# A change to a kernel

A Trainium2 kernel in raw Bass. Each change is traced through the code before it is run; then its result is given, and at the end why.

## The inputs

From the reference program:

~~~python
kernel_name = 'mk_gnn_preln_d1_gnn_r8_1a4c0d'
_drawn_inputs = setup_inputs
def setup_inputs(seed: int=0):
    np.random.seed(seed)
    _w = jnp.asarray
    def _rec_inputs():
        import jax
        import jax.numpy as jnp
        _gk = jax.random.key(seed)
        x = -0.0005121 + 1.001 * jax.random.normal(jax.random.fold_in(_gk, 1), (6250, 64), jnp.float32)
        _s = jax.random.randint(jax.random.fold_in(_gk, 2), (100000,), 0, 6250, jnp.int32)
        _d = jax.random.randint(jax.random.fold_in(_gk, 3), (100000,), 0, 6250, jnp.int32)
        _loop = jnp.arange(6250, dtype=jnp.int32)
        src = jnp.concatenate([_s, _d, _loop])
        dst = jnp.concatenate([_d, _s, _loop])
        _o = jnp.argsort(dst, stable=True)
        src = src[_o]
        dst = dst[_o]
        edge_attr_64 = -8.16379e-05 + 0.999858 * jax.random.normal(jax.random.fold_in(_gk, 12), (206250, 64), jnp.float32)
        return (x, src, dst, edge_attr_64)
    x, src, dst, edge_attr_64 = _rec_inputs()
    def _L0_gnn_setup():
        import jax, jax.numpy as jnp
        import numpy as np
        N_NODES = 6250
        N_EDGES = 200000
        HID = 64
        key = jax.random.key(seed)
        ks = jax.random.split(key, 8)
        node_feat = jax.random.normal(ks[0], (N_NODES, HID), dtype=jnp.float32)
        edge_feat = jax.random.normal(ks[1], (N_EDGES, HID), dtype=jnp.float32)
        src = jax.random.randint(ks[2], (N_EDGES,), 0, N_NODES, dtype=jnp.int32)
        dst = jax.random.randint(ks[3], (N_EDGES,), 0, N_NODES, dtype=jnp.int32)
        s1 = 1.0 / np.sqrt(HID)
        s2 = 1.0 / np.sqrt(2 * HID)
        W1 = jax.random.uniform(ks[4], (HID, 2 * HID), jnp.float32, -s1, s1)
        b1 = jax.random.uniform(ks[5], (2 * HID,), jnp.float32, -s1, s1)
        W2 = jax.random.uniform(ks[6], (2 * HID, HID), jnp.float32, -s2, s2)
        b2 = jax.random.uniform(ks[7], (HID,), jnp.float32, -s2, s2)
        return {'node_feat': node_feat, 'edge_feat': edge_feat, 'src': src, 'dst': dst, 'W1': W1, 'b1': b1, 'W2': W2, 'b2': b2}
    _L0_gnn_all = _L0_gnn_setup()
    _L0_gnn_in = {k: v for k, v in _L0_gnn_all.items() if k in ('W1', 'b1', 'W2', 'b2')}
    del _L0_gnn_all
    return {'x': x, 'src': src, 'dst': dst, 'edge_attr_64': edge_attr_64, 'L0_gnn_W1': _L0_gnn_in['W1'], 'L0_gnn_b1': _L0_gnn_in['b1'], 'L0_gnn_W2': _L0_gnn_in['W2'], 'L0_gnn_b2': _L0_gnn_in['b2']}
def setup_inputs(seed=0):
    import zlib
    import numpy as np
    out = dict(_drawn_inputs(seed))
    spreads = {}
    factors = {'L0_gnn_b1': 7.07, 'L0_gnn_b2': 3.761}
    for name, (base, spread) in spreads.items():
        noise = np.random.default_rng([zlib.crc32(name.encode()), seed]).standard_normal(out[name].shape)
        drawn = base * np.exp(spread * noise) if base else spread * noise
        out[name] = jnp.asarray(drawn.astype(out[name].dtype))
    for name, factor in factors.items():
        out[name] = (out[name] * factor).astype(out[name].dtype)
    return out
~~~

## The kernel

This version passes the check below. Parts that the changes do not touch are left out, as marked.

~~~python
import numpy as np
import concourse.bass as bass
from concourse import mybir
from contextlib import ExitStack
def build_gnn_layer(nc, x, src, dst, edge, w1, b1, w2, b2, out):
    f32, i32, bf16 = mybir.dt.float32, mybir.dt.int32, mybir.dt.bfloat16
    ALU = mybir.AluOpType
    ACT = mybir.ActivationFunctionType
    AX = mybir.AxisListType
    P = 128
    N, F = x.shape
    E = dst.shape[0]
    HID = w1.shape[1]
    EPS = 1e-5
    NT = -(-N // P)
    NLAST = N - (NT - 1) * P
    SLOTS = 64
    LAST = NT // 2
    DTS = LAST + 1
    HALF = 56
    assert NT % 2 == 1 and 2 * HALF >= NLAST and HALF % 8 == 0
    ROWP, STEP = 125, 66
    PER = E // ROWP
    PR = PER // STEP
    ROWS = ROWP * PR
    assert ROWS * STEP == E
    CK, KK, W = 18, 2, 24
    CHUNK = P * KK
    RANGE = CK * CHUNK
    SLOT_EDGES = 4
    TILES_E = CK * KK
    BATCH = 32
    HI = 50
    FAR_NODE = -1.0
    def steps_of(j):
        return 16 if j < LAST else HALF // 8
    def step_index(j, u):
        return 16 * j + u
    def batches_of(j):
        return 4 if j < LAST else 2
    def batch_pairs(j, b):
        return BATCH if j < LAST or b == 0 else HALF - BATCH
    def batch_end(n):
        if n < 4 * LAST:
            return 4 * n + 3
        return 16 * LAST + (3 if n == 4 * LAST else HALF // 8 - 1)
    def tiles_in(j):
        return 2 if j < LAST else 1
    def share(number, first, last, turn):
        if not first <= turn <= last:
            return range(0)
        n, t = last - first + 1, turn - first
        return range(number * t // n, number * (t + 1) // n)
    h_dram = nc.dram_tensor("h_rows", (P * NT, F), f32, kind="Internal").ap()
    comb_dram = nc.dram_tensor("comb_rows", (E + SLOTS, 2), i32, kind="Internal").ap()
    ctx = ExitStack()
    with ctx:
        def sb(name, shape, dt=f32):
            return ctx.enter_context(nc.sbuf_tensor(name, shape, dt))
        def ps(name, shape, dt=f32):
            return ctx.enter_context(nc.psum_tensor(name, shape, dt))
        def sem(name):
            return ctx.enter_context(nc.semaphore(name))
# ... lines 64 to 68 left out
        edges = [sb(f"edges{b}", [P, CK, KK * F]) for b in range(SLOT_EDGES)]
        e_hot = [sb(f"e_hot{b}", [P, TILES_E, W]) for b in range(2)]
        lo_hot = [sb(f"lo_hot{b}", [P, BATCH, P], bf16) for b in range(2)]
        hi_hot = [sb(f"hi_hot{b}", [P, BATCH, HI], bf16) for b in range(2)]
# ... lines 73 to 151 left out
        turn_ps = ps("turn_ps", [P, 512])
# ... lines 153 to 159 left out
        SLICES = 2
        CUTS = [NT * s // SLICES for s in range(SLICES + 1)]
# ... lines 162 to 175 left out
        matched, turned, codes_made = sem("matched"), sem("turned"), sem("codes_made")
        hots_made, counted, copied = sem("hots_made"), sem("counted"), sem("copied")
        dst_rows_in = [sem("dst_rows_in0"), sem("dst_rows_in1")]
        rel_made, rel_turned, rel_copied, e_hots = sem("rel_made"), sem("rel_turned"), sem("rel_copied"), sem("e_hots")
        edges_in = [sem(f"edges_in{b}") for b in range(SLOT_EDGES)]
        edges_done, sums_done = sem("edges_done"), sem("sums_done")
        agg_copied, hid_made, relu_made = sem("agg_copied"), sem("hid_made"), sem("relu_made")
        rows_made, rows_added = sem("rows_made"), sem("rows_added")
# ... lines 184 to 186 left out
        def bc(ap, shape):
            return ap.to_broadcast(shape)
        with nc.Block() as block:
            def x_slice_dmas(s):
                return (CUTS[s] < NT - 1) + (CUTS[s + 1] == NT)
            @block.sync
            def _(sp):
# ... lines 194 to 200 left out
                for s in range(SLICES):
                    lo, hi = CUTS[s], CUTS[s + 1]
                    full = min(hi, NT - 1)
                    sp.dma_start(x_sb[:, lo:full, :],
                                 x[lo * P:full * P, :].rearrange("(t p) f -> p t f", p=P)).then_inc(x_in[s], 16)
# ... lines 206 to 218 left out
                def load_edges(t, first):
                    if t >= SLOT_EDGES:
                        sp.wait_ge(edges_done, t - SLOT_EDGES + 1)
                    for c in range(0, CK, CK // 2):
                        sp.dma_start(edges[t % SLOT_EDGES][:, c:c + CK // 2, :],
                                     edge[bass.ds(first + c * CHUNK, RANGE // 2), :].rearrange(
                                         "(c p k) f -> p c (k f)", p=P, k=KK)).then_inc(edges_in[t % SLOT_EDGES], 16)
                def load_dst_rows(j, h, first):
                    sp.dma_start(dst_rows[j % 2][h * CK:(h + 1) * CK, :],
                                 dst[bass.ds(first, RANGE)].rearrange("(c e) -> c e", e=CHUNK)
                                 ).then_inc(dst_rows_in[j % 2], 16)
                def store_rows(f):
                    sp.wait_ge(rows_added, f + 1)
                    if f < LAST:
                        sp.dma_start(out[2 * f * P:(2 * f + 2) * P, :].rearrange("(h p) f -> p h f", p=P),
                                     o_sb[f % 2][:, :, :]).then_inc(rows_out[f % 2], 16)
                    else:
                        sp.dma_start(out[2 * f * P:N, :], o_sb[f % 2][0:NLAST, 0, :]).then_inc(rows_out[f % 2], 16)
                sp.wait_ge(comb_made, 3)
                for j in range(DTS):
                    if j < LAST:
                        sp.wait_ge(r0_made, j + 1)
                        _, firsts = nc.values_load_multi_w_load_instructions(
                            r0_i[0:1, 2 * j:2 * j + 2], engines=[mybir.EngineType.SP], min_val=0, max_val=E - RANGE,
                            skip_runtime_bounds_check_because="held to the last range of edges")
                    else:
                        firsts = [E - RANGE]
                    if j >= 2:
                        sp.wait_ge(rel_made, j - 1)
                    for h in range(tiles_in(j)):
                        load_dst_rows(j, h, firsts[h])
                    for h in range(tiles_in(j)):
                        load_edges(2 * j + h, firsts[h])
                    if j == 1:
                        sp.wait_ge(h_made, SLICES)
                        sp.dma_start(h_dram.rearrange("(t p) f -> p t f", p=P), h_sb[:, :, :]).then_inc(h_out, 16)
                    if j >= 2:
                        store_rows(j - 2)
                store_rows(DTS - 2)
                store_rows(DTS - 1)
                sp.wait_ge(h_out, 16)
                sp.wait_ge(rows_out[0], 16 * (LAST // 2 + 1))
                sp.wait_ge(rows_out[1], 16 * ((LAST + 1) // 2))
            @block.scalar
            def _(act):
                comb4 = comb_sb.rearrange("p (e q) -> p e q", q=4)
                act.wait_ge(dst_in, 48)
                nc.scalar.copy(comb_sb.bitcast(f32).rearrange("p (e q) -> p e q", q=2)[:, :, 1],
                               dst_sb[:, 0:PER]).then_inc(comb_made, 1)
                act.wait_ge(split_made, 1)
                nc.scalar.copy(comb4[:, :, 1], hi_i).then_inc(comb_made, 1)
                act.wait_ge(split_made, 2)
                nc.scalar.copy(comb4[:, :, 0], lo_i).then_inc(comb_made, 1)
                for s in range(SLICES):
                    at = slice(CUTS[s], CUTS[s + 1])
                    act.wait_ge(mean_sub, s + 1)
                    nc.scalar.activation(sq_sb[:, at, :], h_sb[:, at, :], ACT.Square).then_inc(squared, 1)
                act.wait_ge(var_made, SLICES)
                nc.scalar.activation(std[:, :], var[:, :], ACT.Sqrt, bias=eps_col[:, 0:1],
                                     scale=1.0 / F).then_inc(std_made, 1)
                act.wait_ge(h_made, SLICES)
                nc.scalar.copy(h_parts[:, :, 0, :], h_sb[:, :, :]).then_inc(part_made, 1)
                def take_part(part):
                    act.wait_ge(rest_made, part)
                    nc.scalar.copy(h_parts[:, :, part, :], sq_sb).then_inc(part_made, 1)
                def take_codes(j):
                    act.wait_ge(turned, j + 1)
                    if j >= 2:
                        act.wait_ge(hots_made, 4 * (j - 1))
                    nc.scalar.copy(codes[j % 2][:, :, :, :],
                                   bc(codes_ps.rearrange("p (c i o) -> p c i o", c=2, o=1), [P, 2, P, 2])
                                   ).then_inc(codes_made, 1)
                def take_rel(j):
                    act.wait_ge(rel_turned, j + 1)
                    if j >= 2:
                        act.wait_ge(e_hots, 2 * (j - 1))
                    used = tiles_in(j) * CK
                    nc.scalar.copy(rel_sb[j % 2][:, :, :, :].rearrange("p h c k -> p k (h c)")[:, :, 0:used],
                                   rel_ps.rearrange("p (k r) -> p k r", k=KK)[:, :, 0:used]).then_inc(rel_copied, 1)
                def copy_agg(f):
                    act.wait_ge(sums_done, f + 1)
                    act.wait_ge(edges_done, min(2 * f + 2, NT))
                    if f >= 1:
                        act.wait_ge(hid_made, f)
                    cols = 2 * P if f < LAST else 2 * HALF
                    nc.scalar.copy(agg_sb[:, 0:cols], sum_ps[f % 2][:, 0:cols]).then_inc(agg_copied, 1)
                def relu(f):
                    act.wait_ge(hid_made, f + 1)
                    act.wait_ge(w_in, 80)
                    if f >= 1:
                        act.wait_ge(rows_made, f)
                    cols = 2 * P if f < LAST else 2 * HALF
                    nc.scalar.activation(hid_sb[:, 0:cols], hid_ps[:, 0:cols], ACT.Relu,
                                         bias=b1_col[:, 0:1]).then_inc(relu_made, 1)
                def copy_counts(j, u):
                    g = step_index(j, u)
                    act.wait_ge(counted, g + 1)
                    half = P if j < LAST else HALF
                    nc.scalar.copy(
                        counts[j % 2][:, :, 0:2 * half].rearrange("p s (h i) -> p h s i", h=2)[:, :, :, 8 * u:8 * u + 8],
                        count_ps[g % 2][:, :, 0:8 * NT].rearrange("p h (i s) -> p h s i", s=NT)).then_inc(copied, 1)
                take_codes(0)
                for j in range(DTS + 1):
                    f = j - 2
                    if f >= 0:
                        copy_agg(f)
                    for u in range(steps_of(j) if j < DTS else 0):
                        copy_counts(j, u)
                        if u == 0 and f >= 0:
                            relu(f)
                        if j == 0 and u == 3:
                            take_part(1)
                        if j == 0 and u == 10:
                            take_part(2)
                        if u == 6:
                            take_rel(j)
                        if u == 9 and j + 1 < DTS:
                            take_codes(j + 1)
                relu(DTS - 2)
                copy_agg(DTS - 1)
                relu(DTS - 1)
            @block.gpsimd
            def _(pool):
                steps = [0]
                def chain(instruction):
                    steps[0] += 1
                    instruction.then_inc(pool_step, 1)
                    pool.wait_ge(pool_step, steps[0])
                def table(ap, pattern, base, by_partition=0):
                    return nc.gpsimd.iota(ap, pattern, base=base, channel_multiplier=by_partition,
                                          allow_small_or_imprecise_dtypes=True)
                nc.gpsimd.memset(pad_sb[:, 0:1], 0.0)
                chain(nc.gpsimd.memset(pad_sb[:, 1:2], FAR_NODE))
                nc.gpsimd.memset(rp_f[:, :], float(E))
                nc.gpsimd.memset(r0_f[:, :], float(E - RANGE))
                nc.gpsimd.memset(ones_b[:, :], 1.0)
                table(iota_lo[:, :], [[1, P]], 0)
                chain(table(iota_hi[:, :], [[2, HI]], 0))
                pool.sem_inc(const_made, 1)
                nc.gpsimd.memset(ones[:, :], 1.0)
                table(iota_p[:, :], [[0, 1]], 0, 1)
                table(iota_w[:, :], [[1, W]], 0)
                table(low_raw[:, :], [[31, 5], [8, 4]], -8)
                chain(table(node_f[:, :], [[P, NT + 1]], 0, 1))
                nc.gpsimd.tensor_scalar(node_f[:, NT:NT + 1], node_f[:, NT:NT + 1], float(HALF - P), None, ALU.add)
                chain(nc.gpsimd.affine_select(out=wide[:, :], in_=ones[:, :], compare_op=ALU.is_equal, fill=0.0,
                                              base=P - 1, pattern=[[-1, 2 * P]], channel_multiplier=1))
                chain(nc.gpsimd.tensor_copy(ident_b[:, :], ident))
                pool.sem_inc(const_made, 1)
                def edge_tables():
                    last_shift = float(NLAST - (31 * 4 + 16))
                    nc.gpsimd.tensor_scalar(tile_base[:, :], iota_p[0:2 * CK, :], float(CK), None, ALU.is_ge)
                    nc.gpsimd.tensor_scalar(low_row[:, 0, :], low_raw[:, 0:CK], 0.0, float(P - W), ALU.max, ALU.min)
                    chain(nc.gpsimd.tensor_scalar(low_row[:, 1, :], low_raw[:, 0:CK], last_shift, 0.0, ALU.add, ALU.max))
                    nc.gpsimd.tensor_scalar(tile_base[:, :], tile_base[:, :], float(P), None, ALU.mult)
                    chain(nc.gpsimd.tensor_scalar(low_row[:, 1, :], low_row[:, 1, :], float(P - W), None, ALU.min))
                    for v in range(2):
                        last = nc.gpsimd.tensor_tensor(
                            win_tab[:, v, :, :],
                            bc(iota_w[:, :].rearrange("p (o w) -> p o w", o=1), [P, CK, W]),
                            bc(low_row[:, v, :].rearrange("p (c o) -> p c o", o=1), [P, CK, W]), ALU.add)
                    chain(last)
                    pool.sem_inc(const_made, 1)
                def gather_rows(j):
                    if j >= 2:
                        pool.wait_ge(below_made, j - 1)
                    for h in range(tiles_in(j)):
                        t = 2 * j + h
                        nc.gpsimd.indirect_dma_start(
                            out=g2[j % 2][:, h, :], out_offset=None, in_=dst.rearrange("(r e) -> r e", e=STEP),
                            in_offset=bass.IndirectOffsetOnAxis(ap=row_i[:, t:t + 1], axis=0)).then_inc(rows_in[j % 2], 16)
                def find_below(j):
                    n = tiles_in(j)
                    pool.wait_ge(rows_in[j % 2], 32 * (j // 2) + 16 * n)
                    if j >= 2:
                        pool.wait_ge(cnt_made, j - 1)
                    for h in range(n):
                        last = nc.gpsimd.tensor_scalar(below[j % 2][:, h, :], g2[j % 2][:, h, :],
                                                       node_f[:, 2 * j + h:2 * j + h + 1], None, ALU.is_lt)
                    last.then_inc(below_made, 1)
                def place_ranges(j):
                    n = tiles_in(j)
                    if j >= 2:
                        pool.wait_ge(ell_in[j % 2], 32 * (j // 2))
                    pool.wait_ge(rp_made, j + 1)
                    if j < LAST:
                        nc.gpsimd.tensor_scalar(r0_f[0:1, 2 * j:2 * j + n], rp_f[0:1, 2 * j:2 * j + n],
                                                float(E - RANGE), None, ALU.min).then_inc(r0_set, 1)
                    nc.gpsimd.tensor_copy(ell_idx[j % 2][:, 0:n], rp_f[:, 2 * j:2 * j + n]).then_inc(idx_made, 1)
                    if j < LAST:
                        pool.wait_ge(r0_set, j + 1)
                        nc.gpsimd.tensor_copy(r0_i[0:1, 2 * j:2 * j + n], r0_f[0:1, 2 * j:2 * j + n]).then_inc(r0_made, 1)
                    else:
                        pool.wait_ge(shift_made, 1)
                        nc.gpsimd.tensor_copy(ell_idx[j % 2][0:HALF, 1:2], shift_f[0:HALF, :]).then_inc(idx_made, 1)
                def gather_slots(j):
                    pool.wait_ge(idx_made, j + 1 + (j == LAST))
                    if j >= 2:
                        pool.wait_ge(turned, j - 1)
                    for h in range(2):
                        rows = HALF if j == LAST and h == 1 else P
                        nc.gpsimd.indirect_dma_start(
                            out=ell[j % 2][0:rows, h, :, :].rearrange("p s w -> p (s w)"), out_offset=None,
                            in_=comb_dram[:, :],
                            in_offset=bass.IndirectOffsetOnAxis(ap=ell_idx[j % 2][0:rows, h:h + 1], axis=0)
                        ).then_inc(ell_in[j % 2], 16)
                def make_rel(j):
                    n = tiles_in(j)
                    pool.wait_ge(dst_rows_in[j % 2], 32 * (j // 2) + 16 * n)
                    if j >= 2:
                        pool.wait_ge(rel_turned, j - 1)
                    nc.gpsimd.tensor_scalar(rel_rows[j % 2][0:n * CK, :], dst_rows[j % 2][0:n * CK, :],
                                            float(2 * j * P), tile_base[0:n * CK, 0:1],
                                            ALU.subtract, ALU.subtract).then_inc(rel_made, 1)
                def rest_of_h(part):
                    whole = h_sb[:, :, :] if part == 0 else sq_sb
                    pool.wait_ge(part_made, part + 1)
                    if part:
                        pool.wait_ge(rest_made, part)
                    nc.gpsimd.tensor_tensor(sq_sb, whole, h_parts[:, :, part, :], ALU.subtract).then_inc(rest_made, 1)
                pool.wait_ge(rows_made_idx, 1)
                gather_rows(0)
                for j in range(DTS):
                    if j + 1 < DTS:
                        gather_rows(j + 1)
                    find_below(j)
# ... lines 445 to 454 left out
                    if j == 2:
                        pool.wait_ge(w_in, 80)
                        nc.gpsimd.tensor_tensor(x_sb[:, :, :], x_sb[:, :, :],
                                                bc(b2_all[:, :].rearrange("p (o f) -> p o f", o=1), [P, NT, F]),
                                                ALU.add).then_inc(bias_added, 1)
                make_rel(DTS - 1)
            @block.vector
            def _(dve):
                steps = [0]
                def chain(instruction):
                    steps[0] += 1
                    instruction.then_inc(dve_step, 1)
                    dve.wait_ge(dve_step, steps[0])
                def per_node(ap, s):
                    count = CUTS[s + 1] - CUTS[s]
                    return bc(ap[:, CUTS[s]:CUTS[s + 1]].rearrange("p (t o) -> p t o", o=1), [P, count, F])
                def subtract_mean(s):
                    at = slice(CUTS[s], CUTS[s + 1])
                    dve.wait_ge(x_in[s], 16 * x_slice_dmas(s))
                    chain(nc.vector.tensor_reduce(mean[:, at], x_sb[:, at, :], AX.X, ALU.add))
                    chain(nc.vector.tensor_scalar(mean[:, at], mean[:, at], 1.0 / F, None, ALU.mult))
                    nc.vector.tensor_tensor(h_sb[:, at, :], x_sb[:, at, :], per_node(mean, s),
                                            ALU.subtract).then_inc(mean_sub, 1)
                def variance(s):
                    at = slice(CUTS[s], CUTS[s + 1])
                    dve.wait_ge(squared, s + 1)
                    nc.vector.tensor_reduce(var[:, at], sq_sb[:, at, :], AX.X, ALU.add).then_inc(var_made, 1)
                def normalize():
                    dve.wait_ge(std_made, 1)
                    chain(nc.vector.reciprocal(rstd[:, :], std[:, :]))
                    for s in range(SLICES):
                        part = h_sb[:, CUTS[s]:CUTS[s + 1], :]
                        nc.vector.scalar_tensor_tensor(out=part, in0=part, scalar=0.0, in1=per_node(rstd, s),
                                                       op0=ALU.max, op1=ALU.mult).then_inc(h_made, 1)
# ... lines 489 to 496 left out
                    def against(out_ap, table_ap, values, width, op):
                        return nc.vector.tensor_tensor(
                            out_ap.rearrange("p (k w) -> p k w", w=width),
                            bc(table_ap.rearrange("p (o w) -> p o w", o=1), [ROWP, PR, width]),
                            bc(values[:, :, :], [ROWP, PR, width]), op)
# ... lines 502 to 504 left out
                def split_src():
                    dve.wait_ge(src_in, 16)
                    nc.vector.tensor_scalar(hi_i, src_sb, 7, 1, ALU.logical_shift_right,
                                            ALU.logical_shift_left).then_inc(split_made, 1)
                    nc.vector.tensor_scalar(lo_i, src_sb, P - 1, None, ALU.bitwise_and).then_inc(split_made, 1)
                def take_rows():
                    dve.wait_ge(rows_found, 1)
                    chain(nc.vector.tensor_scalar(row_base[:, :], row_ps, -1.0, 0.0, ALU.add, ALU.max))
                    nc.vector.tensor_copy(row_i[:, :], row_base[:, :]).then_inc(rows_made_idx, 1)
                    dve.wait_ge(rows_made_idx, 1)
                    chain(nc.vector.tensor_scalar(row_base[:, :], row_base[:, :], float(STEP), None, ALU.mult))
                def count_below(j):
                    n = tiles_in(j)
                    dve.wait_ge(below_made, j + 1)
                    nc.vector.tensor_reduce(cnt[j % 2][:, 0:n], below[j % 2][:, 0:n, :], AX.X, ALU.add).then_inc(cnt_made, 1)
                def set_pointers(j):
                    n = tiles_in(j)
                    dve.wait_ge(cnt_made, j + 1)
                    nc.vector.tensor_tensor(rp_f[:, 2 * j:2 * j + n], cnt[j % 2][:, 0:n], row_base[:, 2 * j:2 * j + n],
                                            ALU.add).then_inc(rp_made, 1)
                def match(j):
# ... lines 526 to 528 left out
                    words = ell[j % 2][:, :, :, :].rearrange("p h s w -> p (h s w)")
                    nodes, his = words.bitcast(f32)[:, 1::2], words.bitcast(bf16)[:, 1::4]
                    for h in range(2):
                        at = slice(h * SLOTS, (h + 1) * SLOTS)
                        col = 2 * j + h
                        last = nc.vector.scalar_tensor_tensor(out=hi_m[j % 2][:, at], in0=nodes[:, at],
                                                              scalar=node_f[:, col:col + 1], in1=his[:, at],
                                                              op0=ALU.not_equal, op1=ALU.add)
                    last.then_inc(matched, 1)
                def hots(j, b):
                    n = 4 * j + b
# ... lines 540 to 544 left out
                    def one(out_ap, table_ap, which, width):
                        return nc.vector.tensor_tensor(
                            out_ap.rearrange("p i (a t) -> p i a t", t=2),
                            bc(table_ap.rearrange("p (o a t) -> p o a t", o=1, t=2), [P, pairs, width // 2, 2]),
                            bc(codes[j % 2][:, which, first:first + pairs, :].rearrange("p i (o t) -> p i o t", o=1),
                               [P, pairs, width // 2, 2]), ALU.is_equal)
                    one(lo_hot[n % 2][:, 0:pairs, :], iota_lo[:, :], 0, P)
                    one(hi_hot[n % 2][:, 0:pairs, :], iota_hi[:, :], 1, HI).then_inc(hots_made, 1)
                def edge_hots(m, h):
                    dve.wait_ge(rel_copied, m + 1)
                    t = 2 * m + h
                    if m >= 1:
                        dve.wait_ge(edges_done, t - 1)
                    nc.vector.tensor_tensor(
                        e_hot[h][:, :, :].rearrange("p (c k) w -> p c k w", k=KK),
                        bc(win_tab[:, m // LAST, :, :].rearrange("p c (o w) -> p c o w", o=1), [P, CK, KK, W]),
                        bc(rel_sb[m % 2][:, h, :, :].rearrange("p c (k o) -> p c k o", o=1), [P, CK, KK, W]),
                        ALU.is_equal).then_inc(e_hots, 1)
                def add_rows(f):
                    n = tiles_in(f)
                    dve.wait_ge(rows_made, f + 1)
                    if f == 0:
                        dve.wait_ge(bias_added, 1)
                    if f >= 2:
                        dve.wait_ge(rows_out[f % 2], 16 * (f // 2))
                    nc.vector.tensor_tensor(o_sb[f % 2][:, 0:n, :],
                                            out_ps[:, 0:n * F].rearrange("p (h f) -> p h f", f=F),
                                            x_sb[:, 2 * f:2 * f + n, :], ALU.add).then_inc(rows_added, 1)
                def limits():
                    nc.vector.memset(far_t[:, 0:1], float(SLOTS))
                    nc.vector.memset(far_t[:, 5:6], 0.0)
                    for v in range(2):
                        nc.vector.tensor_scalar(far_c[:, v, 0, :], low_row[:, v, :], float(W - 1), iota_p[:, 0:1],
                                                ALU.add, ALU.is_lt)
                        last = nc.vector.tensor_scalar(far_c[:, v, 1, :], low_row[:, v, :], iota_p[:, 0:1], None, ALU.is_le)
                    chain(last)
                    chain(nc.vector.tensor_reduce(far_t[:, 1:5], far_c[:, :, :, :], AX.X, ALU.add))
                    nc.vector.tensor_scalar(far_t[:, 1:5:2], far_t[:, 1:5:2], -float(CHUNK), None, ALU.mult)
                    chain(nc.vector.tensor_scalar(far_t[:, 2:5:2], far_t[:, 2:5:2], float(CHUNK), None, ALU.mult))
                def how_far():
                    dve.wait_ge(far_found, 1)
                    dve.wait_ge(h_out, 16)
                    nc.vector.memset(far_w[:, :], 0.0)
                    chain(nc.vector.tensor_tensor(out_of_order, dst_sb[:, 0:PER], dst_sb[:, 1:PER + 1], ALU.is_gt))
                    nc.vector.tensor_reduce(far_w[0:ROWP, 5:6], out_of_order, AX.X, ALU.max)
                    nc.vector.tensor_tensor(far_d[:, 0, :], next_ps, rp_f[:, 0:NT], ALU.subtract)
                    chain(nc.vector.tensor_tensor(far_d[:, 1, :], base_ps, rp_f[:, 0:NT], ALU.subtract))
                    chain(nc.vector.tensor_tensor(far_d[:, 2, :], far_d[:, 0, :], far_d[:, 1, :], ALU.subtract))
                    nc.vector.tensor_reduce(far_w[:, 0:1], far_d[:, 0, :], AX.X, ALU.max)
                    nc.vector.tensor_reduce(far_w[:, 1:3], far_d[:, 1:3, 0:NT - 1], AX.X, ALU.max)
                    chain(nc.vector.tensor_copy(far_w[:, 3:5], far_d[:, 1:3, NT - 1]))
                    chain(nc.vector.tensor_tensor(far_w[:, :], far_w[:, :], far_t[:, :], ALU.subtract))
                    nc.vector.tensor_reduce(worst[:, :], far_w[:, :], AX.X, ALU.max).then_inc(worst_made, 1)
                def make_flag():
                    dve.wait_ge(worst_turned, 1)
                    chain(nc.vector.tensor_reduce(flag_f[:, :], worst_ps[0:1, :], AX.X, ALU.max))
                    chain(nc.vector.tensor_scalar(flag_f[:, :], flag_f[:, :], 0.0, 1.0, ALU.max, ALU.min))
                    nc.vector.tensor_copy(flag_i[:, :], flag_f[:, :]).then_inc(flag_made, 1)
                nc.vector.memset(x_sb[:, NT - 1, :], 0.0).then_inc(x_zero, 1)
                nc.vector.memset(eps_col[:, :], EPS)
                find_rows()
                split_src()
                take_rows()
                for s in range(SLICES):
                    subtract_mean(s)
                count_below(0)
                set_pointers(0)
                for s in range(SLICES):
                    variance(s)
                normalize()
                count_below(1)
                set_pointers(1)
                match(0)
                dve.wait_ge(const_made, 3)
                for j in range(DTS):
                    for b in range(batches_of(j)):
                        hots(j, b)
                        if b == 0 and j >= 1:
                            edge_hots(j - 1, 0)
                        if b == 1 and j >= 1:
                            edge_hots(j - 1, 1)
                        if b == 1 and j + 1 < DTS:
                            match(j + 1)
                        if b == 1 and j >= 2:
                            add_rows(j - 2)
                        if b == 3 and j == LAST - 2:
                            dve.wait_ge(shifted, 1)
                            nc.vector.tensor_copy(shift_f[0:P - HALF, :], shift_ps[0:P - HALF, :]).then_inc(shift_made, 1)
                        if b == (2 if j + 2 < LAST else 0) and j + 2 < DTS:
                            count_below(j + 2)
                        if b == (3 if j + 2 < LAST else 1) and j + 2 < DTS:
                            set_pointers(j + 2)
                edge_hots(DTS - 1, 0)
                limits()
                how_far()
                add_rows(DTS - 2)
                make_flag()
                add_rows(DTS - 1)
            @block.tensor
            def _(pe):
                pe.wait_ge(first_made, 1)
                for k in range(PR):
                    nc.tensor.matmul(row_ps, l_hot[:, k * P:(k + 1) * P], a_eq[:, k * NT:(k + 1) * NT],
                                     start=(k == 0), stop=False, skip_group_check=True)
                for k in range(PR):
                    last = nc.tensor.matmul(row_ps, ones_b[0:ROWP, :], a_lt[:, k * NT:(k + 1) * NT],
                                            start=False, stop=(k == PR - 1), skip_group_check=True)
                last.then_inc(rows_found, 1)
                pe.wait_ge(const_made, 2)
                def turn_codes(j):
                    pe.wait_ge(matched, j + 1)
                    if j >= 1:
                        pe.wait_ge(codes_made, j)
                    los = ell[j % 2][:, :, :, :].rearrange("p h s w -> p (h s w)").bitcast(bf16)[:, 0::4]
                    nc.tensor.transpose(codes_ps[:, 0:P], los, ident_b[:, :])
                    nc.tensor.transpose(codes_ps[:, P:2 * P], hi_m[j % 2][:, :], ident_b[:, :]).then_inc(turned, 1)
                def turn_rel(j):
                    n = tiles_in(j) * CK
                    pe.wait_ge(rel_made, j + 1)
                    if j >= 1:
                        pe.wait_ge(rel_copied, j)
                    if j == LAST - 1:
                        pe.wait_ge(shift_made, 1)
                    for k in range(KK):
                        last = nc.tensor.transpose(rel_ps[:, k * 2 * CK:k * 2 * CK + n],
                                                   rel_rows[j % 2][0:n, k:CHUNK:KK], ident[0:n, 0:n])
                    last.then_inc(rel_turned, 1)
                def count(j, u):
                    g = step_index(j, u)
                    n = 4 * j + u // 4
                    if u % 4 == 0:
                        pe.wait_ge(hots_made, n + 1)
                    if g >= 2:
                        pe.wait_ge(copied, g - 1)
                    for i in range(8):
                        at = u % 4 * 8 + i
                        for h in range(2):
                            rows = slice(h * SLOTS, (h + 1) * SLOTS)
                            last = nc.tensor.matmul(count_ps[g % 2][:, h, i * NT:(i + 1) * NT],
                                                    lo_hot[n % 2][rows, at, :], hi_hot[n % 2][rows, at, 0:NT],
                                                    start=True, stop=True)
                    last.then_inc(counted, 1)
                def sums(m, his):
                    cols = 2 * P if m < LAST else 2 * HALF
                    parts = h_parts[:, :, :, :].rearrange("p s a f -> p s (a f)")
                    for s in his:
                        if s == 0:
                            nc.tensor.matmul(sum_ps[m % 2][:, 0:cols], parts[:, s, 0:2 * F],
                                             counts[m % 2][:, s, 0:cols], start=True, stop=False,
                                             skip_group_check=True)
                        for a in range(2 if s == 0 else 0, 3):
                            half = slice((3 * s + a) % 2 * F, (3 * s + a) % 2 * F + F)
                            last = nc.tensor.matmul(sum_ps[m % 2][half, 0:cols], parts[:, s, a * F:(a + 1) * F],
                                                    counts[m % 2][:, s, 0:cols], start=False, stop=False,
                                                    skip_group_check=True)
                    return last
                def edge_sums(m, h, tiles):
                    t = 2 * m + h
                    for i in tiles:
                        c, k = i // KK, i % KK
                        if i == 0:
                            pe.wait_ge(edges_in[t % SLOT_EDGES], 32 * (t // SLOT_EDGES + 1))
                            pe.wait_ge(e_hots, t + 1)
                        low = h * P + lows[m // LAST][c]
                        half = slice(k * F, (k + 1) * F)
                        last = nc.tensor.matmul(sum_ps[m % 2][half, low:low + W],
                                                edges[t % SLOT_EDGES][:, c, k * F:(k + 1) * F], e_hot[h][:, i, :],
                                                start=False, stop=False, skip_group_check=True)
                        if i == TILES_E - 1:
                            last.then_inc(edges_done, 1)
                raw = [31 * (c // 4) + 8 * (c % 4) - 8 for c in range(CK)]
                lows = [[min(max(r, 0), P - W) for r in raw],
                        [min(max(r + NLAST - (31 * 4 + 16), 0), P - W) for r in raw]]
                def hidden(f):
                    cols = 2 * P if f < LAST else 2 * HALF
                    pe.wait_ge(agg_copied, f + 1)
                    if f >= 1:
                        pe.wait_ge(rows_added, f)
                    nc.tensor.matmul(hid_ps[:, 0:cols], w1_sb[:, :], agg_sb[:, 0:cols],
                                     start=True, stop=True).then_inc(hid_made, 1)
                def rows(f):
                    pe.wait_ge(relu_made, f + 1)
                    for h in range(tiles_in(f)):
                        n = P if f < LAST else NLAST
                        last = nc.tensor.matmul(out_ps[0:n, h * F:(h + 1) * F], hid_sb[:, h * P:h * P + n], w2_sb[:, :],
                                                start=True, stop=True)
                    last.then_inc(rows_made, 1)
                turn_codes(0)
                for j in range(DTS + 1):
                    m, f = j - 1, j - 2
                    for u in range(16):
                        if j < DTS and u < steps_of(j):
                            count(j, u)
                        if f >= 0 and u == 0:
                            if f == 0:
                                pe.wait_ge(w_in, 80)
                            hidden(f)
                        if f >= 0 and u == 2:
                            rows(f)
                        if m >= 0:
                            if u == 1:
                                pe.wait_ge(copied, step_index(m, 0) + steps_of(m))
                                if m == 0:
                                    pe.wait_ge(part_made, 3)
                                if m >= 2:
                                    pe.wait_ge(agg_copied, m - 1)
                            his = share(NT, 1, 15, u)
                            if len(his):
                                last = sums(m, his)
                                if u == 15:
                                    last.then_inc(sums_done, 1)
                            edge_sums(m, 0, share(TILES_E, 4, 9, u))
                            if tiles_in(m) == 2:
                                edge_sums(m, 1, share(TILES_E, 10, 15, u))
                        if u == 6 and j < DTS:
                            turn_rel(j)
                        if u == 9 and j + 1 < DTS:
                            turn_codes(j + 1)
                        if j == LAST - 2 and u == 13:
                            pe.wait_ge(rp_made, DTS)
                            pe.wait_ge(codes_made, LAST)
                            nc.tensor.matmul(shift_ps[0:P - HALF, :], ident[:, HALF:P], rp_f[:, NT - 1:NT],
                                             start=True, stop=True).then_inc(shifted, 1)
                        if j == LAST and u == 8:
                            pe.wait_ge(r0_set, LAST)
                            pe.wait_ge(rel_copied, DTS)
                            nc.tensor.matmul(next_ps, next_a, rp_f[:, 0:NT], start=True, stop=False)
                            nc.tensor.matmul(next_ps, next_b, rp_f[:, 1:NT + 1], start=False, stop=True)
                            nc.tensor.matmul(base_ps, ones[0:1, 0:P], r0_f[0:1, :], start=True, stop=True
                                             ).then_inc(far_found, 1)
                pe.wait_ge(worst_made, 1)
                nc.tensor.transpose(worst_ps[0:1, :], worst[:, 0:1], ident).then_inc(worst_turned, 1)
                hidden(DTS - 1)
                rows(DTS - 1)
        anew = nc.values_load(flag_i[0:1, 0:1], min_val=0, max_val=1,
                              skip_runtime_bounds_check_because="made as 0 or 1")
        g_cleared, g_in, g_gath, g_hots, g_sums, g_adds, g_cols, g_turn = [
            sem(s) for s in ("g_cleared", "g_in", "g_gathered", "g_hot_made", "g_summed", "g_added", "g_col_made", "g_turn")]
        g_hid, g_relu, g_rows, g_out_made, g_out = [
            sem(s) for s in ("g_hid_made", "g_relu_made", "g_rows_made", "g_out_made", "g_out")]
        G_TILES = E // P
        G_TWICE = (G_TILES + 1) * P - E
        def col(ap, lo):
            return ap[bass.ds(lo, P)].rearrange("(p o) -> p o", o=1)
        def rows_in_tile(t):
            return P if t < NT - 1 else NLAST
        with nc.If(anew):
            with nc.Block() as block:
                @block.sync
                def _(sp):
                    def load(lo, n):
                        sp.wait_ge(g_adds, n * NT + 1)
                        sp.dma_start(g_dst[:, :], col(dst, lo)).then_inc(g_in, 16)
                        sp.dma_start(g_src[:, :], col(src, lo)).then_inc(g_in, 16)
                    with sp.Fori(0, G_TILES) as i:
                        load(i * P, i)
                    load(E - P, G_TILES)
                @block.scalar
                def _(act):
                    def load(lo, n):
                        act.wait_ge(g_adds, n * NT + 1)
                        act.dma_start(g_msg[:, 0, :], edge[bass.ds(lo, P), :]).then_inc(g_in, 16)
                    with act.Fori(0, G_TILES) as i:
                        load(i * P, i)
                    load(E - P, G_TILES)
                @block.gpsimd
                def _(pool):
                    def gather(n):
                        pool.wait_ge(g_in, n * 48 + 48)
                        pool.sem_inc(g_turn, 1)
                        nc.gpsimd.indirect_dma_start(
                            out=g_msg[:, 1, :], out_offset=None, in_=h_dram[:, :],
                            in_offset=bass.IndirectOffsetOnAxis(ap=g_src[:, 0:1], axis=0)).then_inc(g_gath, 16)
                    with pool.Fori(0, G_TILES) as i:
                        gather(i)
                    gather(G_TILES)
                @block.vector
                def _(dve):
                    def tile(n):
                        dve.wait_ge(g_in, n * 48 + 48)
                        nc.vector.tensor_copy(g_rel[:, :], g_dst[:, :]).then_inc(g_cols, 1)
                    def windows(n):
                        with dve.Fori(0, NT) as w:
                            done = dve.snap(n * NT + w)
                            dve.wait_ge(g_cols, n * (NT + 1) + w + 1)
                            nc.vector.tensor_scalar(g_hot[:, :], iota_lo[:, :], g_rel[:, 0:1], None,
                                                    ALU.is_equal).then_inc(g_hots, 1)
                            nc.vector.tensor_scalar(g_rel[:, :], g_rel[:, :], float(-P), None, ALU.add).then_inc(g_cols, 1)
                            dve.wait_ge(g_sums, done + 1)
                            part = agg[0:F, bass.ds(w * P, P)]
                            nc.vector.tensor_tensor(part, part, sum_ps[0][0:F, 0:P], ALU.add).then_inc(g_adds, 1)
                    nc.vector.memset(g_far[:, :], 0.0).then_inc(g_cleared, 1)
                    dve.wait_ge(g_cleared, 1)
                    nc.vector.memset(g_far[0:G_TWICE, :], 1.0e6).then_inc(g_cleared, 1)
                    nc.vector.memset(agg[0:F, :], 0.0).then_inc(g_adds, 1)
                    dve.wait_ge(g_cleared, 2)
                    dve.wait_ge(g_adds, 1)
                    with dve.Fori(0, G_TILES) as i:
                        tile(i)
                        windows(i)
                    tile(G_TILES)
                    dve.wait_ge(g_cols, G_TILES * (NT + 1) + 1)
                    nc.vector.tensor_tensor(g_rel[:, :], g_rel[:, :], g_far[:, :], ALU.add).then_inc(g_cleared, 1)
                    dve.wait_ge(g_cleared, 3)
                    windows(G_TILES)
                @block.tensor
                def _(pe):
                    def tile(n):
                        with pe.Fori(0, NT) as w:
                            pe.wait_ge(g_gath, n * 16 + 16)
                            pe.wait_ge(g_hots, n * NT + w + 1)
                            nc.tensor.matmul(sum_ps[0][0:F, 0:P], g_msg[:, 0, :], g_hot[:, :], start=True, stop=False)
                            nc.tensor.matmul(sum_ps[0][0:F, 0:P], g_msg[:, 1, :], g_hot[:, :],
                                             start=False, stop=True).then_inc(g_sums, 1)
                    with pe.Fori(0, G_TILES) as i:
                        tile(i)
                    tile(G_TILES)
            with nc.Block() as block:
                @block.tensor
                def _(pe):
                    for t in range(NT):
                        n = rows_in_tile(t)
                        if t >= 1:
                            pe.wait_ge(g_out_made, t)
                        nc.tensor.matmul(hid_ps[:, 0:n], w1_sb[0:F, :], agg[0:F, t * P:t * P + n],
                                         start=True, stop=True).then_inc(g_hid, 1)
                        pe.wait_ge(g_relu, t + 1)
                        nc.tensor.matmul(out_ps[0:n, 0:F], hid_sb[:, 0:n], w2_sb[:, :],
                                         start=True, stop=True).then_inc(g_rows, 1)
                @block.scalar
                def _(act):
                    for t in range(NT):
                        n = rows_in_tile(t)
                        act.wait_ge(g_hid, t + 1)
                        nc.scalar.activation(hid_sb[:, 0:n], hid_ps[:, 0:n], ACT.Relu,
                                             bias=b1_col[:, 0:1]).then_inc(g_relu, 1)
                @block.vector
                def _(dve):
                    for t in range(NT):
                        n = rows_in_tile(t)
                        dve.wait_ge(g_rows, t + 1)
                        if t >= 1:
                            dve.wait_ge(g_out, 16 * t)
                        nc.vector.tensor_tensor(o_sb[0][0:n, 0, :], out_ps[0:n, 0:F],
                                                x_sb[0:n, t, :], ALU.add).then_inc(g_out_made, 1)
                @block.sync
                def _(sp):
                    for t in range(NT):
                        n = rows_in_tile(t)
                        sp.wait_ge(g_out_made, t + 1)
                        sp.dma_start(out[t * P:t * P + n, :], o_sb[0][0:n, 0, :]).then_inc(g_out, 16)
                    sp.wait_ge(g_out, 16 * NT)
def kernel(**inputs):
# ... lines 898 to 902 left out
    for name in names:
        a = np.ascontiguousarray(inputs[name])
        arrays[f"in_{name}"] = a
        args.append(nc.dram_tensor(f"in_{name}", a.shape, mybir.dt.from_np(a.dtype), kind="ExternalInput").ap())
    args.append(nc.dram_tensor("out_0", inputs["x"].shape, mybir.dt.float32, kind="ExternalOutput").ap())
# ... lines 908 to 910 left out
~~~

## The check

Each version is built for the chip and then run in the instruction-level simulator with its race detector on. The run must end, and the outputs must be finite and agree with the reference within bounds. A version can fail by a data race, a semaphore race, a deadlock, NaN or inf, wrong values, a read of memory that it has not written, or a refusal by the build. The simulator fills memory that was never written with NaN and refuses most reads of bytes that still belong to an earlier tile. The race detector takes semaphore waits and drains, with what follows from them, as order. Queue order serves between TensorE's matmuls and transposes, except in the row-tile case below; on another engine it does not order a compute instruction's write after an earlier compute instruction's read, whatever the distance. It also counts as data races, when nothing orders them, two engines on one PSUM bank and 32-partition quadrant, reads included; two matmuls from different row tiles of one tiling mode into one bank and quadrant; and two Pool instructions in which different Q7 cores both read or both write the same 16 partitions, the cores being counted from each operand's start partition. A wait on an engine's compute instruction covers its earlier compute instructions. Most reads of SBUF or PSUM bytes last written under another tensor's name are refused, padding included.

## Change 1, to the kernel above

~~~diff
--- before.py
+++ after.py
@@ -324,13 +324,13 @@
                         copy_agg(f)
                     for u in range(steps_of(j) if j < DTS else 0):
                         copy_counts(j, u)
-                        if u == 0 and f >= 0:
+                        if u == 1 and f >= 0:
                             relu(f)
                         if j == 0 and u == 3:
                             take_part(1)
                         if j == 0 and u == 10:
                             take_part(2)
-                        if u == 6:
+                        if u == min(7, steps_of(j) - 1):
                             take_rel(j)
                         if u == 9 and j + 1 < DTS:
                             take_codes(j + 1)
@@ -732,40 +732,39 @@
                 turn_codes(0)
                 for j in range(DTS + 1):
                     m, f = j - 1, j - 2
-                    for u in range(16):
-                        if j < DTS and u < steps_of(j):
-                            count(j, u)
-                        if f >= 0 and u == 0:
+                    for v in range(8):
+                        for u in (2 * v, 2 * v + 1):
+                            if j < DTS and u < steps_of(j):
+                                count(j, u)
+                        if f >= 0 and v == 0:
                             if f == 0:
                                 pe.wait_ge(w_in, 80)
                             hidden(f)
-                        if f >= 0 and u == 2:
+                        if f >= 0 and v == 1:
                             rows(f)
                         if m >= 0:
-                            if u == 1:
+                            if v == 0:
                                 pe.wait_ge(copied, step_index(m, 0) + steps_of(m))
                                 if m == 0:
                                     pe.wait_ge(part_made, 3)
                                 if m >= 2:
                                     pe.wait_ge(agg_copied, m - 1)
-                            his = share(NT, 1, 15, u)
-                            if len(his):
-                                last = sums(m, his)
-                                if u == 15:
-                                    last.then_inc(sums_done, 1)
-                            edge_sums(m, 0, share(TILES_E, 4, 9, u))
+                            last = sums(m, share(NT, 0, 7, v))
+                            if v == 7:
+                                last.then_inc(sums_done, 1)
+                            edge_sums(m, 0, share(TILES_E, 1, 3, v))
                             if tiles_in(m) == 2:
-                                edge_sums(m, 1, share(TILES_E, 10, 15, u))
-                        if u == 6 and j < DTS:
+                                edge_sums(m, 1, share(TILES_E, 4, 7, v))
+                        if v == 3 and j < DTS:
                             turn_rel(j)
-                        if u == 9 and j + 1 < DTS:
+                        if v == 4 and j + 1 < DTS:
                             turn_codes(j + 1)
-                        if j == LAST - 2 and u == 13:
+                        if j == LAST - 2 and v == 6:
                             pe.wait_ge(rp_made, DTS)
                             pe.wait_ge(codes_made, LAST)
                             nc.tensor.matmul(shift_ps[0:P - HALF, :], ident[:, HALF:P], rp_f[:, NT - 1:NT],
                                              start=True, stop=True).then_inc(shifted, 1)
-                        if j == LAST and u == 8:
+                        if j == LAST and v == 4:
                             pe.wait_ge(r0_set, LAST)
                             pe.wait_ge(rel_copied, DTS)
                             nc.tensor.matmul(next_ps, next_a, rp_f[:, 0:NT], start=True, stop=False)
~~~

### Trace

1. Hunks in order.
 - ACT: `relu(f)` moves from after `copy_counts(j,0)` to after `copy_counts(j,1)` (hid_ps, hid_sb, `relu_made`).
 - ACT: `take_rel(j)` moves from `u == 6` to `u == min(7, steps_of(j) - 1)` (rel_ps, rel_sb, `rel_turned`, `rel_copied`).
 - PE: 16 trips become 8, with counts u=2v, 2v+1 at the head of each (count_ps, `counted`, `copied`).
 - PE: `hidden` goes to v=0 and `rows` to v=1. `sums` spreads over v=0..7, with its three waits at v=0. `edge_sums` of tile 0 goes to v=1..3 and of tile 1 to v=4..7.
 - PE: `turn_rel` goes to v=3, `turn_codes` to v=4, the shift matmul to v=6 and the far matmuls to v=4.

2. Constants: N=6250, NT=49, NLAST=106, LAST=24, DTS=25. `steps_of` is 16 for j<24 and 56//8=7 for j=24.

3. Shares. `share(49,0,7,v)`: v=0 gives 0..5, v=3 gives 18..23, v=7 gives 42..48. All are non-empty, so `last` is defined and `sums_done` rises once per m. s=0 with `start=True` still comes first on the bank, at v=0. `share(36,1,3,v)` gives 12 each for v=1..3. `share(36,4,7,v)` gives 9 each for v=4..7. i=0 and i=35 occur once per tile, so `edges_done` counts as before.

4. Does the pair of counts deadlock with ACT? `count(j,u)` waits `copied >= g - 1`, so it needs the copy of index g-2. count(j,1) needs copy (j-1,15), and count(j,3) needs copy (j,1). ACT runs copy(j,0), copy(j,1), relu(f). relu needs `hid_made` f+1 from `hidden(f)`, which PE issues after count(j,1). PE then issues counts 2 and 3, which need copies (j,0) and (j,1), both ahead of relu. `rows(f)` then waits on relu. There is no cycle.

5. Does take_rel deadlock? ACT runs copy(j,7), then waits `rel_turned` j+1. PE issues count(j,6), count(j,7) and then `turn_rel(j)` at v=3. Count(j,7) needs copy(j,5), and count(j,8) needs copy(j,6). For j=24, take_rel is at u=6, and PE v=3 issues count(24,6) then turn_rel. Both progress. take_codes(j+1) follows copy(j,9), and PE issues turn_codes(j+1) after count(j,9), so that progresses too.

6. DVE side. edge_sums(m,0) at v=1 needs `e_hots` 2m+1, produced after hots(j,0). That edge_hots waits `edges_done >= 2m-1`, met in the previous PE stage. edge_sums(m,1) at v=4 needs edge_hots(m,1), after hots(j,1), and that waits `edges_done >= 2m`, met at the previous v=7. add_rows(j-2) waits `rows_made` j-1, given at v=1 before any count that needs hots(j,2). SP's store_rows(j-2) needs the same add. Nothing loops, as far as the partly omitted `hots` and `match` allow.

7. Sum buffers. sum_ps[m%2] is rewritten at v=0 after `agg_copied >= m-1`, which covers copy_agg(m-2). counts[m%2] are read after `copied >= step_index(m,0)+steps_of(m)`. Copies of stage j into counts[j%2] follow copy_agg(j-2), which waited `sums_done`. The final stage j=25 runs hidden(23), sums(24), rows(23) against ACT's copy_agg(23), relu(23). These close.

8. The transposes' bank. `turn_ps` is `[P, 512]` fp32, which is 2 KiB, one bank. The view lines for codes_ps and rel_ps are left out. Can they be elsewhere? count_ps[b] holds two 392-column fp32 groups, and a matmul output must stay in one bank, so the pair takes 4 banks. sum_ps takes 2, turn_ps 1, and hid_ps/out_ps the remaining one. The Trainium skill's PSUM page gives 8 banks, so there is no bank left for a separate rel_ps or codes_ps. The waits fit sharing as well: the shift matmul waits `codes_made`, and turn_rel(LAST-1) waits `shift_made`. rel_ps and codes_ps are therefore taken to share turn_ps.

9. turn_rel(j) writing while ACT reads codes_ps: take_codes(j) ran in ACT stage j-1. PE at v=3 has waited on copy(j,5) through count(j,7), and that wait covers earlier ACT work. Closed.

10. turn_codes(j+1) writing while ACT reads rel_ps in take_rel(j): what orders them? turn_codes waits `matched, j + 2` and `codes_made, j + 1`. The latter covers take_codes(j), in stage j-1. The last ACT wait before it in PE is count(j,9): `copied >= 16j+8`, covering copies 0..16j+7, that is up to copy(j,7).
 - Before the change, take_rel(j) stood after copy(j,6) and before copy(j,7), so it was covered.
 - After it, `u == min(7, ...)` puts take_rel(j) after copy(j,7) and before copy(j,8). `copied = 16j+8` is reached before take_rel starts.

11. Is there an indirect route? `rel_copied` j+1 is waited on only by edge_hots(j, .), in DVE stage j+1, by turn_rel(j+1), and by the far matmuls. Pool's make_rel waits `rel_turned`, a PE signal, which does not cover the ACT read. edge_sums(m,1) at v=4 waits edge_hots(j-1,1), which waited only on `rel_copied` j. match(j+1) has left-out waits, but it runs in DVE program order before hots(j,2). Its printed inputs are the gathered slots and hi_m, with no link to rel_sb.

12. By hand at j=0. ACT: copy 7, `copied`=8, wait `rel_turned` 1, take_rel(0) reads rel_ps on 128 partitions. PE: turn_rel(0), count 8 (`copied>=7`), count 9 (`copied>=8`), turn_codes(1) after `matched>=2`, `codes_made>=1`. Both are already met or independent of take_rel(0). The transpose writes turn_ps in all four quadrants with nothing ordering it after the read. The PSUM page requires separation per bank and quadrant even at disjoint columns.

13. Other places in turn_ps. The shift matmul at j=22, v=6 waits `codes_made` 24. take_codes(23) follows take_rel(22), so that is covered. The far matmuls wait `rel_copied, DTS`. Stage 24 issues no turn_codes. These close.

14. hid/out bank: `hidden(f)` waits `rows_added` f and `rows(f)` waits `relu_made` f+1. DVE reads out_ps after `rows_made`. The relu move opens nothing.

15. Weighing: no deadlock and no wrong index was found. The one fault is the lost order between ACT's rel_ps read and PE's next codes transpose in the same bank, present for every j from 0 to 23. It rests on an inferred placement that the bank count supports. The forecast is a data race reported as a PSUM bank conflict, at the first stage.

Verdict before the run: it fails with a data race (chance of passing: 6 in 100).

### Result

The version failed with a data race.

~~~text
PsumBankConflict: PSUM bank conflict (core 0): PE WRITE(turn_ps) and the earlier Activation READ(turn_ps) both use PSUM bank 7, partitions 0-31, and nothing orders them: the earlier instruction is Activation instruction #18 and engine PE is only synchronized with Activation instructions through #17.
Prior Instruction I-1097 : ACT TensorCopy wait:S[rel_turned]>=1 out=[dt.float32@rel_sb0_set:[[72, 128], [1, 2], [2, 36]]] in=[dt.float32@turn_ps_set+128:[[512, 128], [1, 72]]]  update:S[rel_copied]++1
Current Instruction I-4060 :  PE Matmult wait:S[codes_made]>=1 out=[dt.bfloat16@turn_ps_set:[[1024, 128], [1, 128]]] in=[dt.bfloat16@ident_b_set:[[128, 128], [1, 128]], dt.bfloat16@ell1_set:[[512, 128], [4, 128]]] start_tensor_calc=True stop_tensor_calc=True is_transpose=True tile_size=(128, 128) tile_position=(0, 0) 
~~~

## Trying a fix

Steps 10 to 12 found this fault. Activation instruction #18 is `take_rel(0)`, the `rel_copied` update; PE knows Activation only through #17, the copy that makes `copied` 8. The PE write is the first transpose of `turn_codes(1)`, which needs a wait on `rel_copied`.

~~~diff
--- before.py
+++ after.py
@@ -656,4 +656,5 @@
                     if j >= 1:
                         pe.wait_ge(codes_made, j)
+                        pe.wait_ge(rel_copied, j)
                     los = ell[j % 2][:, :, :, :].rearrange("p h s w -> p (h s w)").bitcast(bf16)[:, 0::4]
                     nc.tensor.transpose(codes_ps[:, 0:P], los, ident_b[:, :])
~~~

`turn_codes(j)` now waits for `take_rel(j - 1)`, whose `turn_rel(j - 1)` PE has already issued at v=3; its copies and `e_hots` need nothing later, so no cycle appears. The wait covers every stage from 0 to 23 and both transposes, and `take_rel` stays where the change put it. The remaining risk is a second conflict in the left-out bank views or in `hots` and `match`. Chance of passing: 91 in 100.

The patched version passed the check.

The run confirms the cure: it passes with no second fault, though the patched version was not run on a chip. The wait orders the two accesses that need it and keeps the change whole. It rules out the overlap of `turn_codes(j + 1)` with `take_rel(j)`, which the shared bank forbids; PE's later instructions wait behind it. Putting `take_rel(j)` back ahead of `copy_counts(j, 7)` would also restore the order, at the cost of that line of the change.

## Why change 1 failed

The deciding rule is in the stated check, and the Trainium skill's PSUM page agrees: two engines on one bank and quadrant need an order, even at different columns. Before the change the order was a by-product of the wait on `copied`.

On a chip, the PSUM page says, accesses that overlap in time raise `PSUM_COLLISION` and can return wrong read data. The hazard is therefore real, though timing decides whether it strikes.

The trace in hindsight. The verdict was right. Step 10 decided it, with steps 11 and 12 closing the other routes.

Step 9 is false for j=24: "waited on copy(j,5) through count(j,7)". `steps_of(24)` is 7, so the last count is `count(24,6)`, which waits `copied >= 389` and covers `copy_counts(24,4)`. That still covers `take_codes(24)` of stage 23. Steps 9 and 10 also place `take_codes(j)` in stage j-1, which is false for j=0: `take_codes(0)` runs before the loop, which is still early enough.

Step 11 is false in "waited only on `rel_copied` j". `edge_hots(j-1,1)` also waits `edges_done >= 2j-2` for j>=2. That is a PE signal, so the conclusion stands. Step 11 also calls `hi_m` an input of `match(j+1)`. The printed code writes `hi_m` there and reads the gathered slots and `node_f`. Neither read has a link to `rel_sb`, so this does not change the conclusion either.

Step 8 inferred the shared bank from a bank count over left-out lines; the message settles it as `turn_ps`, bank 7. Steps 6 and 11 leaned on partly left-out `hots` and `match`. The passing run of the patched version settles the doubts about deadlock and the moved `relu`.

To carry over. When an instruction is moved past an increment on its own engine, check which waits elsewhere covered it through that increment. Do this especially when another engine next writes a different view of the same PSUM bank.
